# A change to a kernel

A Trainium2 kernel in raw Bass. Each change is traced through the code before it is run; then its result is given, and at the end why.

## The kernel

This version passes the check below. Parts that the changes do not touch are left out, as marked.

~~~python
import concourse.bass as bass
# ... lines 2 to 8 stand in the diff
    def mark(self, ins):
        self.n += 1
        ins.then_inc(self.sem, 1)
        return self.n
    def need(self, n):
        self.eng.wait_ge(self.sem, n)
    def own(self, ins):
        self.need(self.mark(ins))
# ... lines 17 to 25 left out
        self.index, self.first, self.blocks, self.nodes = index, first_block * rows, blocks, blocks * rows
# ... lines 27 to 29 left out
        self.index, self.chunks = index, chunks
        self.first_block, self.blocks = chunks[0].a, chunks[-1].z - chunks[0].a
        self.nodes = sum(c.nodes for c in chunks)
        self.max_tiles = (2 * self.nodes - experts) // tile + experts
class ChunkSems:
    def __init__(self, sem, chunks):
        self.x = [sem(f"s_chunk_x{c.index}") for c in chunks]
        self.stored = [sem(f"s_stored{c.index}") for c in chunks]
        self.lin, self.sum, self.var, self.root, self.scale = (
# ... lines 39 to 52 stand in the diff
def gnn_moe_layer(nc, x, src, dst, edge_w, w_gnn, b_gnn, w_gate, b_gate, w1, b1, w2, b2, out):
    f32, f32r, i32 = mybir.dt.float32, mybir.dt.float32r, mybir.dt.int32
    ACT, ALU, AX = mybir.ActivationFunctionType, mybir.AluOpType, mybir.AxisListType
    N, D = x.shape
    E = src.shape[0]
    X = w_gate.shape[1]
    H = w1.shape[2]
    KD, KH = D // 128, H // 128
    EPS = 1e-5
    NEG = -3.0e38
    P, NB, CB = 125, 25, 5
    NC = NB // CB
    assert P * NB == N
    PA = 112
    T = 256
    TH = T // 128
# ... lines 69 to 72 left out
    GT, WIN = 4, 64
    GE = GT * 128
    NG = -(-E // GE)
    NP = NG // 2
# ... lines 77 to 80 left out
    CHUNKS = []
    for n in CHUNK_BLOCKS[0] + CHUNK_BLOCKS[1]:
        CHUNKS.append(Chunk(len(CHUNKS), CHUNKS[-1].z if CHUNKS else 0, n, P))
    L0 = len(CHUNK_BLOCKS[0])
# ... lines 85 to 103 stand in the diff
        return by_partition(a[c.first - first:c.first - first + c.nodes, :], c.blocks)
    def flat(a):
        return a.rearrange("p a b -> p (a b)")
    SPANS = ((0, PA), (PA, P))
    with ExitStack() as ctx:
        def sb(name, shape, dt=f32, stack=ctx):
            return stack.enter_context(nc.sbuf_tensor(name, shape, dt))
        def pb(name, shape):
            return ctx.enter_context(nc.psum_tensor(name, shape, f32))
        def sem(name):
            return ctx.enter_context(nc.semaphore(name))
        ident = sb("ident", [128, 128])
# ... lines 116 to 121 stand in the diff
        thr = sb("thr", [128, X, TPE])
        thr_w = sb("thr_w", [1, NWIN])
        pad_i = sb("pad_i", [128, TH], i32)
        pad_row = [sb(f"pad_row{s.index}", [128, NH]) for s in SETS]
        node1 = [sb(f"node1_{s.index}", [128, s.blocks]) for s in SETS]
        chunk_end = sb("chunk_end", [1, len(CHUNKS) - 1])
        bias_bc = sb("bias_bc", [128, D])
        bg_bc = sb("bg_bc", [128, X])
# ... lines 130 to 144 left out
        before_i = sb("before_i", [1, 1], i32)
        acc = sb("acc", [128, KD, N + WIN])
        idx_ring = sb("idx_ring", [128, RING], i32)
# ... lines 148 to 174 stand in the diff
        def weight_parts(k):
            return [sb(f"{n}_{k}", shape, f32r) for n, shape in
# ... lines 177 to 182 left out
            e_f, xe_f, we_f = (sb(n, [NG, GE], f32, early) for n in ("e_f", "xe_f", "we_f"))
            base_f = sb("base_f", [NG, 3], f32, early)
# ... lines 185 to 195 stand in the diff
        gat_i = sb("gat_i", [128, TH], i32)
        add_i = sb("add_i", [128, TH], i32)
        ps_h = pb("ps_h", [128, 2, 512])
        ps_o = pb("ps_o", [128, 2, 512])
        ps_y = pb("ps_y", [128, 512])
# ... lines 201 to 208 stand in the diff
        s_dve, s_pool, s_zero_rows, s_go = sem("s_dve"), sem("s_pool"), sem("s_zero_rows"), sem("s_go")
        s_over, s_cuts = sem("s_over"), sem("s_cuts")
        s_var, s_root, s_scale = sem("s_var"), sem("s_root"), sem("s_scale")
        s_rows, s_cols, s_tables, s_b1_t, s_next = sem("s_rows"), sem("s_cols"), sem("s_tables"), sem("s_b1_t"), sem("s_next")
# ... lines 213 to 215 left out
        ch = ChunkSems(sem, CHUNKS)
        sems = [SetSems(sem, s, TH) for s in SETS]
        block = ctx.enter_context(nc.Block())
        def split_steps(x, which):
            w1_hi, w1_lo, w2_hi, w2_lo = parts[x % 2]
# ... lines 221 to 231 stand in the diff
            return a, z, eng.value_load(cuts_i[0:1, 1, i:i + 1], min_val=0, max_val=UMAX - 2)
        @block.sync
        def _(sp):
# ... lines 235 to 277 left out
            for s in SETS:
                first = s.chunks[0].first
# ... lines 280 to 288 stand in the diff
                for e in range(X):
# ... lines 290 to 292 left out
            sp.wait_ge(s_zero_rows, 16)
# ... lines 294 to 296 left out
        def _(pool):
            own = Order(pool, s_pool).own
            def ramp(to, pattern, base=0, step=0):
                own(pool.iota(to, pattern, base=base, channel_multiplier=step, allow_small_or_imprecise_dtypes=True))
# ... lines 301 to 305 left out
            own(pool.affine_select(out=tri[:, :], in_=ones[:, :], compare_op=ALU.is_gt, fill=0.0,
                                   base=0, pattern=[[1, 128]], channel_multiplier=-1))
# ... lines 308 to 313 stand in the diff
            for s in SETS:
                ramp(pad_row[s.index][:, :], [[0, NH // TH], [128, TH]], base=N + 1 - s.chunks[0].first, step=1)
                for c in s.chunks:
                    ramp(node1[s.index][:, c.a - s.first_block:c.z - s.first_block], [[1, c.blocks]],
# ... lines 318 to 333 stand in the diff
            pool.sem_inc(s_const, 1)
            def gather_pair(q, u):
                for h in range(RING // 2):
                    pool.wait_ge(q.idx, u * (RING // 2) + h + 1)
                    pool.sem_inc(s_go, 1)
# ... lines 339 to 351 left out
            for s, q in zip(SETS, sems):
# ... lines 353 to 356 left out
                for h in range(TH):
                    pool.indirect_dma_start(out, bass.IndirectOffsetOnAxis(pad_i[:, h:h + 1], 0),
                                            zeros[:, h, :], None, compute_op=ALU.add).then_inc(q.added[h], 16)
# ... lines 360 to 388 stand in the diff
                                                    ost[:, h, :], None, compute_op=ALU.add).then_inc(q.added[h], 16)
                for h in range(TH):
# ... lines 391 to 400 left out
        def _(act):
# ... lines 402 to 436 left out
            def group(u, j):
                numbers(main, u + 1, u + 1, j)
# ... lines 439 to 444 left out
            def normalise(c):
                act.wait_ge(ch.scale, c.index + 1)
                if c.index >= 2:
# ... lines 448 to 454 stand in the diff
                    act.wait_ge(ch.yt, b + 1)
                    if b >= 2:
                        act.wait_ge(ch.gate, b - 1)
                    nc.scalar.activation(yt_sb[:, b % 2, :, :],
                                         places[b % 2][:, 0:KD * 128].rearrange("q (k p) -> q k p", p=128)[:, :, 0:P],
# ... lines 460 to 480 stand in the diff
                        with act.If(n):
                            if j is None:
# ... lines 483 to 514 stand in the diff
                    nxt = k * X + e + 1
                    first = act.value_load(starts[k][0:1, e:e + 1], min_val=e, max_val=s.max_tiles - 1)
# ... lines 517 to 536 left out
        def _(pe):
# ... lines 538 to 573 left out
            def group(u, j):
                sum_group(main, u, j)
# ... lines 576 to 581 left out
            def linear(c):
                pe.wait_ge(main.acc, COMPLETE[c.index] * 2 + 2)
                if c.index:
                    pe.wait_ge(ch.yt_sb, c.a)
                    pe.wait_ge(ch.logits, c.index)
                v = acc[:, :, c.first:c.first + c.nodes].rearrange("q k (p b) -> q k b p", b=c.blocks)
                for b in range(c.a, c.z):
                    if b >= c.a + 2:
                        pe.wait_ge(ch.sum, b - 1)
                    for m in range(KD):
                        last = nc.tensor.matmul(places[b % 2][0:P, 0:D], v[:, m, b - c.a, :], wn_sb[:, m, :],
                                                start=(m == 0), stop=(m == KD - 1))
                    last.then_inc(ch.lin, 1)
# ... lines 595 to 600 left out
            def turn(c):
                for b in range(c.a, c.z):
                    pe.wait_ge(ch.y, b + 1)
                    if b >= c.a + 2:
                        pe.wait_ge(ch.yt_sb, b - 1)
                    for m in range(KD):
                        last = nc.tensor.transpose(places[b % 2][:, m * 128:m * 128 + P],
                                                   yr[:, c.index % 2, b - c.a, m * 128:(m + 1) * 128], ident[0:P, 0:P])
                    last.then_inc(ch.yt, 1)
# ... lines 610 to 631 stand in the diff
                        with pe.If(n):
                            if j is None:
# ... lines 634 to 679 stand in the diff
                    for h in range(TH):
                        for m in range(KD):
                            last = nc.tensor.transpose(ps_y[:, m * T + h * 128:m * T + (h + 1) * 128],
                                                       yg[:, h, m * 128:(m + 1) * 128], ident[:, :])
                    last.then_inc(q.tile_t, 1)
# ... lines 685 to 723 left out
        def _(dve):
# ... lines 725 to 833 left out
            def group(u, j):
                add_group(main, u, u, j)
                windows(main, u + 1, u + 1, j)
# ... lines 837 to 846 left out
            def residual(c):
                seen = []
                for b in range(c.a, c.z + 2):
                    if b < c.z:
                        dve.wait_ge(ch.lin, b + 1)
                        place = xr[:, c.index % 2, b - c.a, :]
                        V.tensor_tensor(place, places[b % 2][0:P, 0:D], place, ALU.add).then_inc(ch.sum, 1)
                    if c.a < b <= c.z:
                        dve.wait_ge(ch.sum, b)
                        seen.append(mark(V.bn_stats(bn[:, b - 1, :], xr[:, c.index % 2, b - 1 - c.a, :])))
                    if b >= c.a + 2:
                        need(seen[b - 2 - c.a])
                        last = mark(V.bn_aggr(mv[:, b - 2, :], bn[:, b - 2, :]))
                need(last)
# ... lines 861 to 872 stand in the diff
                pairs(done, u)
# ... lines 874 to 892 stand in the diff
                        with dve.If(n):
                            if j is None:
                                pairs(a, z)
                            else:
                                group(a, j)
# ... lines 898 to 903 left out
                    dve.sem_inc(s_cuts, 1)
# ... lines 905 to 1028 stand in the diff
                    first = dve.value_load(starts[k][0:1, e:e + 1], min_val=e, max_val=s.max_tiles - 1)
                    end = dve.value_load(starts[k][0:1, e + 1:e + 2], min_val=e + 1, max_val=s.max_tiles)
# ... lines 1031 to 1036 stand in the diff
                            dve.wait_ge(q.gelu, (g * NQ + j) * 2 + 6)
                            V.tensor_copy(h_hi[:, js, :], h_in).then_inc(q.h_hi, 1)
                            dve.wait_ge(q.h_hi, g * NQ + j + 1)
                            V.tensor_tensor(h_lo[:, js, :], h_in, h_hi[:, js, :].bitcast(f32),
                                            ALU.subtract).then_inc(q.h_split, 1)
# ... lines 1042 to 1046 left out
                            dve.wait_ge(q.added[h], (g + 1) * 16)
                        V.tensor_tensor(ost[:, :, :], ps_o[:, :, 0:D],
# ... lines 1049 to 1055 stand in the diff
_INS = ["x", "src", "dst", "edge_weight", "L0_gnn_weight", "L0_gnn_bias", "L0_ffn_Wg", "L0_ffn_bg",
        "L0_ffn_W1", "L0_ffn_b1", "L0_ffn_W2", "L0_ffn_b2"]
def kernel(**inputs):
# ... lines 1059 to 1063 left out
    for name in _INS:
        a = np.ascontiguousarray(inputs[name])
        arrays[f"in_{name}"] = a
        args.append(nc.dram_tensor(f"in_{name}", a.shape, mybir.dt.from_np(a.dtype), kind="ExternalInput").ap())
    nodes, features = inputs["x"].shape
    args.append(nc.dram_tensor("result", (nodes + PAD_ROWS, features), mybir.dt.float32, kind="ExternalOutput").ap())
    gnn_moe_layer(nc, *args)
    run = run_bass_kernel_spmd(nc, [arrays], core_ids=[0])
    return run.results[0]["result"][:nodes]
~~~

## The check

Each version is built for the chip and then run in the instruction-level simulator with its race detector on. The run must end, and the outputs must be finite and agree with the reference within bounds. A version can fail by a data race, a semaphore race, a deadlock, NaN or inf, wrong values, a read of memory that it has not written, or a refusal by the build. The simulator fills memory that was never written with NaN and refuses most reads of bytes that still belong to an earlier tile.

## Change 1, to the kernel above

~~~diff
--- before.py
+++ after.py
@@ -2,7 +2,7 @@
 from concourse import mybir
 from contextlib import ExitStack
 PAD_ROWS = 256
-CHUNK_BLOCKS = ((3, 3, 3, 3), (5, 5, 3))
+CHUNK_BLOCKS = ((4, 3, 3, 2), (5, 6, 2))
 class Order:
     def __init__(self, eng, sem):
         self.eng, self.sem, self.n = eng, sem, 0
@@ -39,14 +39,16 @@
             sem(f"s_{n}") for n in ("lin", "sum", "chunk_var", "chunk_root", "chunk_scale"))
         self.y, self.yt, self.yt_sb, self.gate, self.logits = (
             sem(f"s_{n}") for n in ("y", "yt", "yt_sb", "gate", "logits"))
+        self.delta, self.exp, self.weights, self.mask, self.rank = (
+            sem(f"s_{n}") for n in ("delta", "exp", "gate_weights", "mask", "rank"))
+        self.onehot, self.onehot_used = sem("s_onehot"), sem("s_onehot_used")
 class SetSems:
     def __init__(self, sem, s, halves):
         def own(what):
             return sem(f"s{s.index}_{what}")
-        self.delta, self.exp, self.mask, self.rank = map(own, ("delta", "exp", "mask", "rank"))
-        self.onehot, self.onehot_used, self.route = map(own, ("onehot", "onehot_used", "route"))
+        self.route = own("route")
         self.tile_in = [own(f"tile_in{h}") for h in range(halves)]
-        self.tile_t, self.y_hi, self.y_split = map(own, ("tile_t", "y_hi", "y_split"))
+        self.tile_t, self.tile_w, self.y_hi, self.y_split = map(own, ("tile_t", "tile_w", "y_hi", "y_split"))
         self.hidden, self.gelu, self.h_hi, self.h_split = map(own, ("hidden", "gelu", "h_hi", "h_split"))
         self.result, self.biased, self.staged, self.index = map(own, ("result", "biased", "staged", "index"))
         self.added = [own(f"added{h}") for h in range(halves)]
@@ -85,19 +87,22 @@
     SETS = [NodeSet(0, CHUNKS[:L0], T, X), NodeSet(1, CHUNKS[L0:], T, X)]
     BM = max(s.blocks for s in SETS)
     CM = max(c.blocks for c in CHUNKS)
-    NH = TH * max(s.max_tiles for s in SETS)
+    TPE = -(-max(s.nodes for s in SETS) // T)
+    CAP = TH * TPE
+    NH = X * CAP
     NHP = NH + 2 * TH
-    TPE = -(-max(s.nodes for s in SETS) // T)
+    NT = max(s.max_tiles for s in SETS) + 2
+    DY = D + X
     assert CHUNKS[-1].z == NB
     RB = 3
     COMPLETE = [-(-((c.first + c.nodes) * E * 100 // N + 36 * 2 * GE) // (200 * GE)) for c in CHUNKS[:-1]] + [NP]
-    DURING = 5
+    DURING = 2
     U0 = COMPLETE[L0 - 1] + DURING
     UMAX = max(U0 + SETS[0].max_tiles, NP) + 2
-    REST = 6
-    assert NP - REST + 1 >= COMPLETE[-2]
+    REST = 8
+    assert NP - REST + 1 >= COMPLETE[L0] and NP - REST + 5 >= COMPLETE[-2]
     xn_d = nc.dram_tensor("xn_d", (N, D), f32, kind="Internal").ap()
-    y_d = [nc.dram_tensor(f"y{s.index}_d", (s.nodes, D), f32, kind="Internal").ap() for s in SETS]
+    y_d = [nc.dram_tensor(f"y{s.index}_d", (s.nodes, DY), f32, kind="Internal").ap() for s in SETS]
     def by_partition(a, blocks):
         return a.rearrange("(p b) d -> p b d", b=blocks)
     def of_chunk(a, c, first=0):
@@ -116,6 +121,8 @@
         iota_w = sb("iota_w", [128, 128])
         iota_x = sb("iota_x", [128, X])
         iota_mx = sb("iota_mx", [128, X])
+        iota_h = sb("iota_h", [128, NH])
+        tile_no = sb("tile_no", [1, NT])
         tri = sb("tri", [128, 128])
         ones = sb("ones", [128, 128])
         zeros = sb("zeros", [128, PAD_ROWS // 128, D])
@@ -148,27 +155,31 @@
         G = sb("G", [128, RING, D])
         S = sb("S", [128, RING, WIN])
         xr = sb("xr", [P, 2, CM, D])
-        yr = sb("yr", [P, 2, CM, D])
+        yr = sb("yr", [P, 2, CM, DY])
         yt_sb = sb("yt_sb", [128, 2, KD, P])
         bn = sb("bn", [P, NB, 6])
         mv = sb("mv", [P, NB, 2])
         ve, sq, nwt, rstd, nmr = (sb(n, [P, NB]) for n in ("ve", "sq", "nwt", "rstd", "nmr"))
-        lg, lg2, cand, oh1, oh2, mask, slotpos, prod, tot = (
-            sb(n, [P, BM, X]) for n in ("lg", "lg2", "cand", "oh1", "oh2", "mask", "slotpos", "prod", "tot"))
-        m1, m2, i1, i2, dl, ex = (sb(n, [P, BM]) for n in ("m1", "m2", "i1", "i2", "dl", "ex"))
-        gw = sb("gw", [P, 2, BM])
-        SHB, SHX = 8, 4
-        scan = [sb(f"scan{k}", [P, SHB + BM, X]) for k in range(2)]
+        lg, lg2, cand, mask, slotpos, wsum = (
+            sb(n, [P, CM, X]) for n in ("lg", "lg2", "cand", "mask", "slotpos", "wsum"))
+        oh, prod = (sb(n, [P, 2, CM, X]) for n in ("oh", "prod"))
+        dl, ex = (sb(n, [P, CM]) for n in ("dl", "ex"))
+        top, ich, gw = (sb(n, [P, 2, CM]) for n in ("top", "ich", "gw"))
+        run = sb("run", [P, BM + 1, X])
+        SHX = 4
         cmp = sb("cmp", [P, X, TPE])
         tl = sb("tl", [P, X])
         scx = [sb(f"scx{k}", [P, SHX + X]) for k in range(2)]
-        pos = sb("pos", [P, 2, BM])
-        pos_i, hi_i, lo_i = (sb(n, [P, 2, BM], i32) for n in ("pos_i", "hi_i", "lo_i"))
-        hi_f, lo_f = (sb(n, [P, 2, BM]) for n in ("hi_f", "lo_f"))
+        short = sb("short", [1, X])
+        grid = sb("grid", [1, X, NT])
+        tcol = sb("tcol", [1, NT])
+        pos = sb("pos", [P, 2, CM])
+        pos_i, hi_i, lo_i = (sb(n, [P, 2, CM], i32) for n in ("pos_i", "hi_i", "lo_i"))
+        hi_f, lo_f, col_f = (sb(n, [P, 2, CM]) for n in ("hi_f", "lo_f", "col_f"))
         padz = sb("padz", [128, NH])
         slot_read = [sb(f"slot_read{s.index}", [128, NHP], i32) for s in SETS]
         slot_add = [sb(f"slot_add{s.index}", [128, NHP], i32) for s in SETS]
-        slot_w = [sb(f"slot_w{s.index}", [128, NHP]) for s in SETS]
+        tile_col = [sb(f"tile_col{s.index}", [1, NT], i32) for s in SETS]
         starts = [sb(f"starts{s.index}", [1, X + 1], i32) for s in SETS]
         w1_raw = sb("w1_raw", [128, KD, H])
         w2_raw = sb("w2_raw", [128, KH, D])
@@ -185,11 +196,12 @@
         parts.append(weight_parts(1))
         with ExitStack() as routing:
             oh_lo = sb("oh_lo", [P, 2, 2, RB, 128], f32, routing)
-            oh_hi = sb("oh_hi", [P, 2, 2, RB, 2, NH], f32, routing)
+            oh_hi = sb("oh_hi", [P, 2, 2, RB, NH], f32, routing)
         hf = sb("hf", [128, 2, 2, T])
         h_hi = sb("h_hi", [128, KH, T], f32r)
         h_lo = sb("h_lo", [128, KH, T], f32r)
-        yg = sb("yg", [128, TH, D])
+        yg = sb("yg", [128, TH, DY])
+        w_next, w_now = (sb(n, [128, TH, X]) for n in ("w_next", "w_now"))
         y_hi = sb("y_hi", [128, KD, T], f32r)
         y_lo = sb("y_lo", [128, KD, T], f32r)
         ost = sb("ost", [128, TH, D])
@@ -201,8 +213,9 @@
         ps_m = pb("ps_m", [128, 512])
         ps_agg = pb("ps_agg", [128, 2, 512])
         ps_b1 = ps_m[:, 256:256 + X * KH]
-        places = (ps_m, ps_y)
+        places = (ps_h[:, 0, :], ps_y)
         ps_gate = ps_o[0:P, 0, :]
+        ps_inv = ps_m[:, 0:NH]
         s_const, s_edge_zero, s_xn_rows, s_xn = sem("s_const"), sem("s_edge_zero"), sem("s_xn_rows"), sem("s_xn")
         s_dst, s_src, s_weights, s_small, s_b1 = sem("s_dst"), sem("s_src"), sem("s_weights"), sem("s_small"), sem("s_b1")
         s_x = [sem(f"s_x{c}") for c in range(NC)]
@@ -221,11 +234,13 @@
             raw, hi, lo = (w1_raw, w1_hi, w1_lo) if which == 1 else (w2_raw, w2_hi, w2_lo)
             raw, hi, lo = (flat(a[:, :, :]) for a in (raw, hi, lo))
             return [(raw[:, c:c + SC], hi[:, c:c + SC], lo[:, c:c + SC]) for c in range(0, KD * H, SC)]
-        BESIDE = {name: (COMPLETE[L0 - 1] + n // 2, n % 2) for n, name in enumerate(
-            ("residual", "scaled", "logits", "first", "second", "scanned", "slots", "step0", "step1", "step2"))}
-        assert 2 * DURING == len(BESIDE)
-        def steps_of(blocks):
-            return [(b, min(b + RB, blocks)) for b in range(0, blocks, RB)]
+        STEPS_OF = []
+        for s in SETS:
+            of_set = [(c, b, min(b + RB, c.blocks)) for c in s.chunks for b in range(0, c.blocks, RB)]
+            for n, (c, lo, hi) in enumerate(of_set):
+                STEPS_OF.append((len(STEPS_OF), c, lo, hi, n == 0, n == len(of_set) - 1))
+        def steps_of(c):
+            return [step for step in STEPS_OF if step[1] is c]
         def cut_of(eng, i):
             a = eng.value_load(cuts_i[0:1, 0, i:i + 1], min_val=0, max_val=UMAX - 2)
             z = eng.value_load(cuts_i[0:1, 0, i + 1:i + 2], min_val=0, max_val=UMAX - 2)
@@ -280,9 +295,12 @@
                 for c in s.chunks:
                     sp.wait_ge(ch.y, c.z)
                     for a, z in SPANS:
-                        rows = (slice(a, z), c.index % 2, slice(0, c.blocks), slice(None))
-                        sp.dma_start(of_chunk(y_d[s.index], c, first)[a:z, :, :], yr[rows]).then_inc(ch.stored[c.index], 16)
-                        sp.dma_start(of_chunk(out, c)[a:z, :, :], xr[rows]).then_inc(ch.stored[c.index], 16)
+                        sp.dma_start(of_chunk(out, c)[a:z, :, :],
+                                     xr[a:z, c.index % 2, 0:c.blocks, :]).then_inc(ch.stored[c.index], 16)
+                    sp.wait_ge(ch.weights, c.index + 1)
+                    for a, z in SPANS:
+                        sp.dma_start(of_chunk(y_d[s.index], c, first)[a:z, :, :],
+                                     yr[a:z, c.index % 2, 0:c.blocks, :]).then_inc(ch.stored[c.index], 16)
                     if c.index + 2 < len(CHUNKS):
                         sp.wait_ge(ch.stored[c.index], 64)
                         load_x(CHUNKS[c.index + 2])
@@ -308,6 +326,8 @@
             ramp(iota_w[:, :], [[1, 128]])
             ramp(iota_x[:, :], [[1, X]])
             ramp(iota_mx[:, :], [[1, X]], base=-X)
+            ramp(iota_h[:, :], [[1, NH]], base=-NH)
+            ramp(tile_no[:, :], [[1, NT]])
             ramp(thr[:, :, :], [[0, X], [T, TPE]])
             ramp(thr_w[:, :], [[WIN, NWIN]])
             ramp(pad_i[:, :], [[128, TH]], base=N, step=1)
@@ -318,16 +338,15 @@
                          base=c.first - s.chunks[0].first + 1, step=c.blocks)
                 own(pool.memset(slot_read[s.index][:, :], 0))
                 own(pool.memset(slot_add[s.index][:, :], 0))
-                own(pool.memset(slot_w[s.index][:, :], 0.0))
             for t in (rel_t, src_t, ew_t):
                 own(pool.memset(t[:, NG:2 * UMAX, :], 0))
             own(pool.memset(base_r[:, NG:2 * UMAX], 0.0))
+            own(pool.memset(run[:, 0, :], 0.0))
             for c in CHUNKS[:-1]:
                 own(pool.memset(chunk_end[:, c.index:c.index + 1], float(c.first + c.nodes)))
             for i in range(REST + 1):
                 own(pool.memset(cut_lo[:, i:i + 1], float(NP - REST + i if i else 0)))
             for k in range(2):
-                own(pool.memset(scan[k][:, 0:SHB, :], 0.0))
                 own(pool.memset(scx[k][:, 0:SHX], 0.0))
             own(pool.memset(zeros[:, :, :], 0.0))
             own(pool.memset(acc[:, :, :], 0.0))
@@ -360,29 +379,32 @@
                 pool.wait_ge(q.route, 1)
                 for c in s.chunks:
                     pool.wait_ge(ch.stored[c.index], 64)
-                def gather(tile, n):
-                    pool.tensor_copy(gat_i[:, :], slot_read[k][:, bass.ds(tile * TH, TH)]).then_inc(q.index, 1)
+                def column(tile):
+                    return pool.value_load(tile_col[k][0:1, bass.ds(tile, 1)], min_val=0, max_val=NH + TH)
+                def gather(col, n):
+                    pool.tensor_copy(gat_i[:, :], slot_read[k][:, bass.ds(col, TH)]).then_inc(q.index, 1)
                     pool.wait_ge(q.index, n)
                     pool.sem_inc(s_go, 1)
                     for h in range(TH):
                         pool.indirect_dma_start(yg[:, h, :], None, y_d[k],
                                                 bass.IndirectOffsetOnAxis(gat_i[:, h:h + 1], 0)).then_inc(q.tile_in[h], 16)
-                gather(0, 1)
-                pool.wait_ge(q.tile_t, 1)
-                gather(1, 2)
+                gather(column(0), 1)
+                pool.wait_ge(q.y_split, 1)
+                gather(column(1), 2)
                 for e in range(X):
                     first = pool.value_load(starts[k][0:1, e:e + 1], min_val=e, max_val=s.max_tiles - 1)
                     end = pool.value_load(starts[k][0:1, e + 1:e + 2], min_val=e + 1, max_val=s.max_tiles)
                     with pool.Fori(first, end) as g:
-                        pool.wait_ge(q.tile_t, g + 2)
-                        gather(g + 2, g * 2 + 3)
+                        col, later = column(g), column(g + 2)
+                        pool.wait_ge(q.y_split, g + 2)
+                        gather(later, g * 2 + 3)
                         if k == 0:
                             gather_pair(main, g + (U0 + 1))
                         for h in range(TH):
                             pool.wait_ge(q.added[h], (g + 1) * 16)
-                        pool.tensor_copy(add_i[:, :], slot_add[k][:, bass.ds(g * TH, TH)]).then_inc(q.index, 1)
+                        pool.tensor_copy(add_i[:, :], slot_add[k][:, bass.ds(col, TH)]).then_inc(q.index, 1)
                         pool.wait_ge(q.index, g * 2 + 4)
-                        pool.wait_ge(q.staged, (g + 1) * TH)
+                        pool.wait_ge(q.staged, (g + 2) * TH)
                         pool.sem_inc(s_go, 1)
                         for h in range(TH):
                             pool.indirect_dma_start(out, bass.IndirectOffsetOnAxis(add_i[:, h:h + 1], 0),
@@ -448,7 +470,7 @@
                     act.wait_ge(ch.stored[c.index - 2], 64)
                 for b in range(c.a, c.z):
                     place = (slice(None), c.index % 2, b - c.a, slice(None))
-                    nc.scalar.activation(yr[place], xr[place], ACT.Identity, bias=nmr[:, b:b + 1],
+                    nc.scalar.activation(yr[place][:, 0:D], xr[place], ACT.Identity, bias=nmr[:, b:b + 1],
                                          scale=rstd[:, b:b + 1]).then_inc(ch.y, 1)
             def copy_turned(c):
                 for b in range(c.a, c.z):
@@ -460,21 +482,26 @@
                                          ACT.Copy).then_inc(ch.yt_sb, 1)
             def chunk_root(c):
                 root(ch.var, ch.root, c.index + 1, c.a, c.z)
+            def exponential(c):
+                act.wait_ge(ch.delta, c.index + 1)
+                nc.scalar.activation(ex[:, 0:c.blocks], dl[:, 0:c.blocks], ACT.Exp).then_inc(ch.exp, 1)
+            def whole_chunk(c, beside):
+                chunk_root(c)
+                beside(0)
+                normalise(c)
+                beside(1)
+                copy_turned(c)
+                beside(2)
+                exponential(c)
+                beside(3)
             done = 0
             for c in SETS[0].chunks:
                 u = COMPLETE[c.index]
                 pairs(done, u)
-                chunk_root(c)
-                group(u, 0)
-                normalise(c)
-                group(u, 1)
-                copy_turned(c)
-                done = u + 1
+                whole_chunk(c, lambda n: group(u + n // 2, n % 2))
+                done = u + 2
             for s, q in zip(SETS, sems):
                 k = s.index
-                def aside(name):
-                    if k == 0:
-                        group(*BESIDE[name])
                 if k == 1:
                     def rest(i, j=None):
                         a, z, n = cut_of(act, i)
@@ -483,32 +510,14 @@
                                 pairs(a, z)
                             else:
                                 group(a, j)
-                    c0, c1, c2 = s.chunks
                     act.wait_ge(s_cuts, 1)
                     rest(0)
-                    chunk_root(c0)
-                    rest(1, 0)
-                    normalise(c0)
-                    rest(1, 1)
-                    copy_turned(c0)
-                    rest(2, 0)
-                    chunk_root(c1)
-                    rest(2, 1)
-                    normalise(c1)
-                    rest(3, 0)
-                    copy_turned(c1)
-                    rest(3, 1)
+                    whole_chunk(s.chunks[0], lambda n: rest(1 + n // 2, n % 2))
+                    rest(3)
                     rest(4)
-                    rest(5)
-                    chunk_root(c2)
-                    normalise(c2)
-                    copy_turned(c2)
-                aside("logits")
-                aside("first")
-                act.wait_ge(q.delta, 1)
-                nc.scalar.activation(ex[:, 0:s.blocks], dl[:, 0:s.blocks], ACT.Exp).then_inc(q.exp, 1)
-                for name in ("second", "scanned", "slots", "step0", "step1", "step2"):
-                    aside(name)
+                    whole_chunk(s.chunks[1], lambda n: rest(5 + n // 2, n % 2))
+                    rest(7)
+                    whole_chunk(s.chunks[2], lambda n: None)
                 act.wait_ge(q.route, 1)
                 act.wait_ge(s_b1_t, 1)
                 for e in range(X):
@@ -610,22 +619,39 @@
                     if b > c.a:
                         gate(c, b - 1)
                 gate(c, c.z - 1)
+            def ranks(c):
+                pe.wait_ge(ch.mask, c.index + 1)
+                mk, n = flat(mask[:, 0:c.blocks, :]), c.blocks * X
+                nc.tensor.matmul(ps_o[0:P, 1, 0:n], tri[0:P, 0:P], mk, start=True, stop=True)
+                nc.tensor.matmul(ps_o[0:P, 1, n:2 * n], ones[0:P, 0:P], mk, start=True, stop=True).then_inc(ch.rank, 1)
+            def slots(c):
+                for n, _, lo, hi, first, last_ in steps_of(c):
+                    pe.wait_ge(ch.onehot, n + 1)
+                    for j in range(2):
+                        for b in range(hi - lo):
+                            last = nc.tensor.matmul(ps_inv, oh_lo[:, n % 2, j, b, :], oh_hi[:, n % 2, j, b, :],
+                                                    start=(first and j == 0 and b == 0),
+                                                    stop=(last_ and j == 1 and b == hi - lo - 1))
+                    last.then_inc(ch.onehot_used, 1)
+            def whole_chunk(c, beside):
+                linear(c)
+                beside(0)
+                beside(1)
+                turn(c)
+                beside(2)
+                ranks(c)
+                beside(3)
+                slots(c)
             done = 0
             for c in SETS[0].chunks:
                 u = COMPLETE[c.index]
                 pairs(done, u)
                 if c.index == 0:
                     pe.wait_ge(s_small, 16 * 5)
-                linear(c)
-                group(u, 0)
-                group(u, 1)
-                turn(c)
-                done = u + 1
+                whole_chunk(c, lambda n: group(u + n // 2, n % 2))
+                done = u + 2
             for s, q in zip(SETS, sems):
-                k, B = s.index, s.blocks
-                def aside(name):
-                    if k == 0:
-                        group(*BESIDE[name])
+                k = s.index
                 if k == 1:
                     def rest(i, j=None):
                         a, z, n = cut_of(pe, i)
@@ -634,46 +660,17 @@
                                 pairs(a, z)
                             else:
                                 group(a, j)
-                    c0, c1, c2 = s.chunks
                     pe.wait_ge(sems[0].biased, end + 1)
                     pe.wait_ge(sems[0].y_split, end + 1)
                     pe.sem_inc(s_over, 1)
                     pe.wait_ge(s_cuts, 1)
                     rest(0)
-                    linear(c0)
-                    rest(1, 0)
-                    rest(1, 1)
-                    turn(c0)
-                    rest(2, 0)
-                    linear(c1)
-                    rest(2, 1)
-                    rest(3, 0)
-                    turn(c1)
-                    rest(3, 1)
+                    whole_chunk(s.chunks[0], lambda n: rest(1 + n // 2, n % 2))
+                    rest(3)
                     rest(4)
-                    rest(5)
-                    linear(c2)
-                    turn(c2)
-                for name in ("logits", "first", "second"):
-                    aside(name)
-                pe.wait_ge(q.mask, 1)
-                mk = flat(mask[:, 0:B, :])
-                nc.tensor.matmul(ps_o[0:P, 0, 0:B * X], tri[0:P, 0:P], mk, start=True, stop=True)
-                nc.tensor.matmul(ps_o[0:P, 1, 0:B * X], ones[0:P, 0:P], mk, start=True, stop=True).then_inc(q.rank, 1)
-                for name in ("scanned", "slots"):
-                    aside(name)
-                ps_inv = ps_m[:, 0:2 * NH]
-                for n, (lo, hi) in enumerate(steps_of(B)):
-                    if n < 3:
-                        aside(f"step{n}")
-                    pe.wait_ge(q.onehot, 3 * n + 3)
-                    for j in range(2):
-                        for b in range(hi - lo):
-                            last = nc.tensor.matmul(ps_inv, oh_lo[:, n % 2, j, b, :],
-                                                    oh_hi[:, n % 2, j, b, :, :].rearrange("p a h -> p (a h)"),
-                                                    start=(n == 0 and j == 0 and b == 0),
-                                                    stop=(hi == B and j == 1 and b == hi - lo - 1))
-                    last.then_inc(q.onehot_used, 1)
+                    whole_chunk(s.chunks[1], lambda n: rest(5 + n // 2, n % 2))
+                    rest(7)
+                    whole_chunk(s.chunks[2], lambda n: None)
                 def transpose_tile(n):
                     for h in range(TH):
                         pe.wait_ge(q.tile_in[h], n * 16)
@@ -861,12 +858,84 @@
                 V.tensor_scalar(ve[:, c.a:c.z], mv[:, c.a:c.z, 1], EPS, None, ALU.add).then_inc(ch.var, 1)
             def chunk_scales(c):
                 scales(ch.root, ch.scale, c.index + 1, c.a, c.z)
-            def logits(c):
+            def bc(a, n):
+                return a.unsqueeze(2).to_broadcast([P, n, X])
+            def bx(a, n):
+                return a.unsqueeze(1).to_broadcast([P, n, X])
+            def choose(logit, j, n):
+                v, cnd = logit[:, 0:n, :], cand[:, 0:n, :]
+                own(V.tensor_reduce(top[:, j, 0:n], v, AX.X, ALU.max))
+                own(V.tensor_tensor(cnd, v, bc(top[:, j, 0:n], n), ALU.is_equal))
+                own(V.scalar_tensor_tensor(out=cnd, in0=cnd, scalar=float(-X), in1=bx(iota_x[0:P, :], n),
+                                           op0=ALU.mult, op1=ALU.add))
+                own(V.tensor_reduce(ich[:, j, 0:n], cnd, AX.X, ALU.min))
+                own(V.tensor_tensor(oh[:, j, 0:n, :], bx(iota_mx[0:P, :], n), bc(ich[:, j, 0:n], n), ALU.is_equal))
+            def choices(c):
+                n = c.blocks
                 dve.wait_ge(ch.gate, c.z)
-                b0 = SETS[c.index >= L0].first_block
-                V.tensor_tensor(lg[:, c.a - b0:c.z - b0, :],
-                                ps_gate[:, 0:c.blocks * X].rearrange("p (b e) -> p b e", e=X),
-                                bg_bc[0:P, :].unsqueeze(1).to_broadcast([P, c.blocks, X]), ALU.add).then_inc(ch.logits, 1)
+                V.tensor_tensor(lg[:, 0:n, :], ps_gate[:, 0:n * X].rearrange("p (b e) -> p b e", e=X),
+                                bx(bg_bc[0:P, :], n), ALU.add).then_inc(ch.logits, 1)
+                dve.wait_ge(ch.logits, c.index + 1)
+                choose(lg, 0, n)
+                own(V.scalar_tensor_tensor(out=lg2[:, 0:n, :], in0=oh[:, 0, 0:n, :], scalar=NEG, in1=lg[:, 0:n, :],
+                                           op0=ALU.mult, op1=ALU.add))
+                choose(lg2, 1, n)
+                V.tensor_tensor(mask[:, 0:n, :], oh[:, 0, 0:n, :], oh[:, 1, 0:n, :], ALU.add).then_inc(ch.mask, 1)
+                V.tensor_tensor(dl[:, 0:n], top[:, 1, 0:n], top[:, 0, 0:n], ALU.subtract).then_inc(ch.delta, 1)
+            def weigh(c):
+                n = c.blocks
+                dve.wait_ge(ch.exp, c.index + 1)
+                own(V.tensor_scalar(dl[:, 0:n], ex[:, 0:n], 1.0, None, ALU.add))
+                own(V.reciprocal(gw[:, 0, 0:n], dl[:, 0:n]))
+                n_g2 = mark(V.tensor_tensor(gw[:, 1, 0:n], ex[:, 0:n], gw[:, 0, 0:n], ALU.mult))
+                V.tensor_tensor(wsum[:, 0:n, :], oh[:, 0, 0:n, :], bc(gw[:, 0, 0:n], n), ALU.mult)
+                need(n_g2)
+                own(V.tensor_tensor(cand[:, 0:n, :], oh[:, 1, 0:n, :], bc(gw[:, 1, 0:n], n), ALU.mult))
+                V.tensor_tensor(yr[:, c.index % 2, 0:n, D:DY], wsum[:, 0:n, :], cand[:, 0:n, :], ALU.add).then_inc(ch.weights, 1)
+            def place(c):
+                n, a = c.blocks, c.a - SETS[c.index >= L0].first_block
+                dve.wait_ge(ch.rank, c.index + 1)
+                rank, tot = (ps_o[0:P, 1, k * n * X:(k + 1) * n * X].rearrange("p (b e) -> p b e", e=X) for k in range(2))
+                for b in range(n):
+                    own(V.tensor_tensor(run[:, a + b + 1, :], run[:, a + b, :], tot[:, b, :], ALU.add))
+                own(V.tensor_tensor(slotpos[:, 0:n, :], run[:, a:a + n, :], rank, ALU.add))
+                own(V.tensor_tensor(prod[:, :, 0:n, :], oh[:, :, 0:n, :],
+                                    slotpos[:, 0:n, :].unsqueeze(1).to_broadcast([P, 2, n, X]), ALU.mult))
+                own(V.tensor_reduce(pos[:, :, 0:n], prod[:, :, 0:n, :], AX.X, ALU.add))
+                own(V.tensor_copy(pos_i[:, :, 0:n], pos[:, :, 0:n]))
+                n_hi = mark(V.tensor_scalar(hi_i[:, :, 0:n], pos_i[:, :, 0:n], 7, None, ALU.arith_shift_right))
+                n_lo = mark(V.tensor_scalar(lo_i[:, :, 0:n], pos_i[:, :, 0:n], 127, None, ALU.bitwise_and))
+                need(n_hi)
+                n_hf = mark(V.tensor_copy(hi_f[:, :, 0:n], hi_i[:, :, 0:n]))
+                need(n_lo)
+                n_lf = mark(V.tensor_copy(lo_f[:, :, 0:n], lo_i[:, :, 0:n]))
+                need(n_hf)
+                n_col = mark(V.scalar_tensor_tensor(out=col_f[:, :, 0:n], in0=ich[:, :, 0:n], scalar=float(CAP),
+                                                    in1=hi_f[:, :, 0:n], op0=ALU.mult, op1=ALU.add))
+                need(n_lf)
+                for m, _, lo, hi, _, _ in steps_of(c):
+                    if m >= 2:
+                        dve.wait_ge(ch.onehot_used, m - 1)
+                    shape = [P, 2, hi - lo, 128]
+                    V.tensor_tensor(oh_lo[:, m % 2, :, 0:hi - lo, :],
+                                    iota_w[0:P, :].unsqueeze(1).unsqueeze(1).to_broadcast(shape),
+                                    lo_f[:, :, lo:hi].unsqueeze(3).to_broadcast(shape), ALU.is_equal)
+                    need(n_col)
+                    for j in range(2):
+                        for b in range(lo, hi):
+                            last = V.tensor_scalar(oh_hi[:, m % 2, j, b - lo, :], iota_h[0:P, :], col_f[:, j, b:b + 1],
+                                                   node1[c.index >= L0][0:P, a + b:a + b + 1], ALU.is_equal, ALU.mult)
+                    last.then_inc(ch.onehot, 1)
+            def whole_chunk(c, beside):
+                residual(c)
+                beside(0)
+                chunk_scales(c)
+                beside(1)
+                choices(c)
+                beside(2)
+                weigh(c)
+                place(c)
+                beside(3)
             done = 0
             for c in SETS[0].chunks:
                 u = COMPLETE[c.index]
@@ -874,19 +943,12 @@
                 if c.index == 0:
                     dve.wait_ge(s_small, 16 * 5)
                     bias(c)
-                residual(c)
-                group(u, 0)
-                chunk_scales(c)
-                group(u, 1)
-                logits(c)
+                whole_chunk(c, lambda n: group(u + n // 2, n % 2))
                 if c.index + 1 < L0:
                     bias(CHUNKS[c.index + 1])
-                done = u + 1
+                done = u + 2
             for s, q in zip(SETS, sems):
                 k, B = s.index, s.blocks
-                def aside(name):
-                    if k == 0:
-                        group(*BESIDE[name])
                 if k == 1:
                     def rest(i, j=None):
                         a, z, n = cut_of(dve, i)
@@ -905,124 +967,45 @@
                     c0, c1, c2 = s.chunks
                     bias(c0)
                     rest(0)
-                    residual(c0)
-                    rest(1, 0)
-                    chunk_scales(c0)
-                    rest(1, 1)
-                    logits(c0)
+                    whole_chunk(c0, lambda n: rest(1 + n // 2, n % 2))
                     bias(c1)
-                    rest(2, 0)
-                    residual(c1)
-                    rest(2, 1)
-                    chunk_scales(c1)
-                    rest(3, 0)
-                    logits(c1)
+                    rest(3)
+                    rest(4)
+                    whole_chunk(c1, lambda n: rest(5 + n // 2, n % 2))
                     bias(c2)
-                    rest(3, 1)
-                    rest(4)
-                    rest(5)
-                    residual(c2)
-                    chunk_scales(c2)
-                    logits(c2)
-                dve.wait_ge(ch.logits, s.chunks[-1].index + 1)
-                def cut(a):
-                    return a[:, 0:B, :] if len(a.shape) == 3 else a[:, 0:B]
-                def bc(a):
-                    return a.unsqueeze(2).to_broadcast([P, B, X])
-                def bx(a):
-                    return a.unsqueeze(1).to_broadcast([P, B, X])
-                def per_block(a):
-                    return a.rearrange("p (b e) -> p b e", e=X)
-                def choose(logit, m, i, oh):
-                    own(V.tensor_reduce(cut(m), cut(logit), AX.X, ALU.max))
-                    own(V.tensor_tensor(cut(cand), cut(logit), bc(cut(m)), ALU.is_equal))
-                    own(V.scalar_tensor_tensor(out=cut(cand), in0=cut(cand), scalar=float(-X), in1=bx(iota_x[0:P, :]),
-                                               op0=ALU.mult, op1=ALU.add))
-                    own(V.tensor_reduce(cut(i), cut(cand), AX.X, ALU.min))
-                    own(V.tensor_tensor(cut(oh), bx(iota_mx[0:P, :]), bc(cut(i)), ALU.is_equal))
-                aside("logits")
-                choose(lg, m1, i1, oh1)
-                aside("first")
-                own(V.scalar_tensor_tensor(out=cut(lg2), in0=cut(oh1), scalar=NEG, in1=cut(lg), op0=ALU.mult, op1=ALU.add))
-                choose(lg2, m2, i2, oh2)
-                V.tensor_tensor(cut(mask), cut(oh1), cut(oh2), ALU.add).then_inc(q.mask, 1)
-                V.tensor_tensor(cut(dl), cut(m2), cut(m1), ALU.subtract).then_inc(q.delta, 1)
-                aside("second")
-                dve.wait_ge(q.rank, 1)
-                ps_rank, ps_tot = per_block(ps_o[0:P, 0, 0:B * X]), per_block(ps_o[0:P, 1, 0:B * X])
-                V.tensor_copy(cut(tot), ps_tot)
-                own(V.tensor_copy(scan[0][:, SHB:SHB + B, :], ps_tot))
-                cur, step = 0, 1
-                while step < B:
-                    a, b = scan[cur], scan[1 - cur]
-                    own(V.tensor_tensor(b[:, SHB:SHB + B, :], a[:, SHB:SHB + B, :], a[:, SHB - step:SHB + B - step, :], ALU.add))
-                    cur, step = 1 - cur, step * 2
-                run = scan[cur]
-                dve.wait_ge(q.exp, 1)
-                n_den = mark(V.tensor_scalar(cut(dl), cut(ex), 1.0, None, ALU.add))
-                chosen = run[:, SHB + B - 1, :]
-                own(V.tensor_tensor(cmp[:, :, :], thr[0:P, :, :], chosen.unsqueeze(2).to_broadcast([P, X, TPE]), ALU.is_lt))
-                n_w1 = mark(V.reciprocal(gw[:, 0, 0:B], cut(dl)))
+                    rest(7)
+                    whole_chunk(c2, lambda n: None)
+                own(V.tensor_tensor(cmp[:, :, :], thr[0:P, :, :], run[:, B, :].unsqueeze(2).to_broadcast([P, X, TPE]), ALU.is_lt))
                 own(V.tensor_reduce(tl[:, :], cmp[:, :, :], AX.X, ALU.add))
-                V.tensor_tensor(gw[:, 1, 0:B], cut(ex), gw[:, 0, 0:B], ALU.mult)
                 own(V.tensor_scalar(scx[0][:, SHX:SHX + X], tl[:, :], 1.0, None, ALU.max))
-                own(V.tensor_tensor(cut(slotpos), run[:, SHB:SHB + B, :], cut(tot), ALU.subtract))
+                V.tensor_scalar(short[:, :], scx[0][0:1, SHX:SHX + X], float(-TH), float(CAP), ALU.mult, ALU.add)
                 cx, step = 0, 1
                 while step < X:
                     a, b = scx[cx], scx[1 - cx]
                     own(V.tensor_tensor(b[:, SHX:SHX + X], a[:, SHX:SHX + X], a[:, SHX - step:SHX + X - step], ALU.add))
                     cx, step = 1 - cx, step * 2
-                before = scx[cx][:, SHX - 1:SHX + X - 1]
                 V.tensor_copy(starts[k][:, :], scx[cx][0:1, SHX - 1:SHX + X])
-                aside("scanned")
-                own(V.tensor_tensor(cut(slotpos), cut(slotpos), ps_rank, ALU.add))
-                own(V.scalar_tensor_tensor(out=cut(slotpos), in0=bx(before), scalar=float(T), in1=cut(slotpos),
-                                           op0=ALU.mult, op1=ALU.add))
-                own(V.tensor_tensor(cut(prod), cut(oh1), cut(slotpos), ALU.mult))
-                n_p = mark(V.tensor_tensor(cut(cand), cut(oh2), cut(slotpos), ALU.mult))
-                V.tensor_reduce(pos[:, 0, 0:B], cut(prod), AX.X, ALU.add)
-                need(n_p)
-                own(V.tensor_reduce(pos[:, 1, 0:B], cut(cand), AX.X, ALU.add))
-                own(V.tensor_copy(pos_i[:, :, 0:B], pos[:, :, 0:B]))
-                V.tensor_scalar(hi_i[:, :, 0:B], pos_i[:, :, 0:B], 7, None, ALU.arith_shift_right)
-                own(V.tensor_scalar(lo_i[:, :, 0:B], pos_i[:, :, 0:B], 127, None, ALU.bitwise_and))
-                V.tensor_copy(hi_f[:, :, 0:B], hi_i[:, :, 0:B])
-                own(V.tensor_copy(lo_f[:, :, 0:B], lo_i[:, :, 0:B]))
-                aside("slots")
-                for n, (lo, hi) in enumerate(steps_of(B)):
-                    if n >= 2:
-                        dve.wait_ge(q.onehot_used, n - 1)
-                    bs, shape = slice(lo, hi), (P, 2, hi - lo)
-                    def bj(a, width):
-                        return a.unsqueeze(3).to_broadcast([*shape, width])
-                    def ramp(width):
-                        return iota_w[0:P, 0:width].unsqueeze(1).unsqueeze(1).to_broadcast([*shape, width])
-                    place = oh_hi[:, n % 2, :, 0:hi - lo, :, :]
-                    n_eq = mark(V.tensor_tensor(place[:, :, :, 1, :], ramp(NH), bj(hi_f[:, :, bs], NH), ALU.is_equal))
-                    V.tensor_tensor(oh_lo[:, n % 2, :, 0:hi - lo, :], ramp(128), bj(lo_f[:, :, bs], 128),
-                                    ALU.is_equal).then_inc(q.onehot, 1)
-                    need(n_eq)
-                    V.tensor_tensor(place[:, :, :, 0, :], place[:, :, :, 1, :],
-                                    node1[k][0:P, bs].unsqueeze(1).unsqueeze(3).to_broadcast([*shape, NH]),
-                                    ALU.mult).then_inc(q.onehot, 1)
-                    V.tensor_tensor(place[:, :, :, 1, :], place[:, :, :, 1, :], bj(gw[:, :, bs], NH),
-                                    ALU.mult).then_inc(q.onehot, 1)
-                    if n < 3:
-                        aside(f"step{n}")
-                dve.wait_ge(q.onehot_used, len(steps_of(B)))
-                own(V.scalar_tensor_tensor(out=padz[:, :], in0=ps_m[:, 0:NH], scalar=0.0, in1=pad_row[k][:, :],
+                own(V.tensor_tensor(grid[:, :, :], tile_no[:, :].unsqueeze(1).to_broadcast([1, X, NT]),
+                                    scx[cx][0:1, SHX:SHX + X].unsqueeze(2).to_broadcast([1, X, NT]), ALU.is_ge))
+                own(V.tensor_tensor(grid[:, :, :], grid[:, :, :], short[:, :].unsqueeze(2).to_broadcast([1, X, NT]), ALU.mult))
+                own(V.tensor_reduce(tcol[:, :], grid[:, :, :].rearrange("p x n -> p n x"), AX.X, ALU.add))
+                V.scalar_tensor_tensor(out=tile_col[k][:, :], in0=tile_no[:, :], scalar=float(TH), in1=tcol[:, :],
+                                       op0=ALU.mult, op1=ALU.add)
+                dve.wait_ge(ch.onehot_used, steps_of(s.chunks[-1])[-1][0] + 1)
+                own(V.scalar_tensor_tensor(out=padz[:, :], in0=ps_inv, scalar=0.0, in1=pad_row[k][:, :],
                                            op0=ALU.is_equal, op1=ALU.mult))
-                V.tensor_copy(slot_w[k][:, 0:NH], ps_m[:, NH:2 * NH])
-                V.tensor_scalar(slot_read[k][:, 0:NH], ps_m[:, 0:NH], -1.0, 0.0, ALU.add, ALU.max)
+                V.tensor_scalar(slot_read[k][:, 0:NH], ps_inv, -1.0, 0.0, ALU.add, ALU.max)
                 own(V.scalar_tensor_tensor(out=slot_add[k][:, 0:NH], in0=padz[:, :], scalar=float(s.chunks[0].first - 1),
-                                           in1=ps_m[:, 0:NH], op0=ALU.add, op1=ALU.add))
+                                           in1=ps_inv, op0=ALU.add, op1=ALU.add))
                 dve.sem_inc(q.route, 1)
                 def split_tile(n):
                     t = flat(y_hi[:, :, :])
                     dve.wait_ge(q.tile_t, n)
+                    V.tensor_copy(w_next[:, :, :], yg[:, :, D:DY]).then_inc(q.tile_w, 1)
                     V.tensor_copy(t, ps_y[:, :]).then_inc(q.y_hi, 1)
                     dve.wait_ge(q.y_hi, n)
                     V.tensor_tensor(flat(y_lo[:, :, :]), ps_y[:, :], t.bitcast(f32), ALU.subtract).then_inc(q.y_split, 1)
+                dve.sem_inc(q.staged, TH)
                 split_tile(1)
                 for e in range(X):
                     nxt = k * X + e + 1
@@ -1031,6 +1014,9 @@
                     if nxt < len(SETS) * X:
                         split_low(nxt, 1)
                     with dve.Fori(first, end) as g:
+                        dve.wait_ge(q.tile_w, g * 2 + 1)
+                        dve.wait_ge(q.staged, (g + 1) * TH)
+                        V.tensor_copy(w_now[:, :, :], w_next[:, :, :]).then_inc(q.tile_w, 1)
                         for j in range(NQ):
                             h_in = hf[:, j % 2, :, :]
                             js = slice(2 * j, 2 * j + 2)
@@ -1049,7 +1035,7 @@
                                         b2_bc[:, e, :].unsqueeze(1).to_broadcast([128, TH, D]), ALU.add).then_inc(q.biased, 1)
                         dve.wait_ge(q.biased, g + 2)
                         for h in range(TH):
-                            V.tensor_scalar(ost[:, h, :], ost[:, h, :], slot_w[k][:, bass.ds(g * TH + h, 1)], None,
+                            V.tensor_scalar(ost[:, h, :], ost[:, h, :], w_now[:, h, e:e + 1], None,
                                             ALU.mult).then_inc(q.staged, 1)
                     if nxt < len(SETS) * X:
                         split_low(nxt, 2)
~~~

### Trace

**Step 1. The hunks, in order.**
- `CHUNK_BLOCKS` becomes (4,3,3,2),(5,6,2). CM goes 5 to 6; the sets keep 12 and 13 blocks.
- Semaphores: delta, exp, mask, rank, onehot and onehot_used move from each set to `ch`; `weights` and a per-set `tile_w` are new.
- NH = X·CAP, NT, DY = D+X, DURING 2, REST 8; `y_d` rows widen.
- New SBUF: `iota_h`, `tile_no`, `oh`, `run`, `short`, `grid`, `tcol`, `tile_col`, `col_f`, `w_next`, `w_now`. `scan` and `slot_w` go; `oh_hi` loses an axis.
- PSUM: `places[0]` moves from `ps_m` to `ps_h` bank 0; `ps_inv` is `ps_m[:,0:NH]`.
- `STEPS_OF` numbers the steps globally.
- SP stores `out` first, then `y_d` after `ch.weights`.
- Pool: new ramps and memset; gather and add columns come from `tile_col`; gathers wait on `y_split`; `staged` is shifted by TH.
- ACT, PE, DVE: routing is done per chunk in `whole_chunk`; weights travel in `yg`.

**Step 2. Chunk schedule.** N = 3125. E is not printed; 50000 is taken for numbers, giving NG 98 and NP 49. Chunk ends at blocks 4,7,10,12,17,23,25 give COMPLETE 9,15,20,24,34,46,49. The assert needs 49-8+1 = 42 ≥ 34 and 46 ≥ 46, which holds. Set 0: each chunk runs groups u and u+1, and `done = u+2` gives 11,17,22,26; U0 = 24+2 = 26. Set 1: the floors `cut_lo` of cuts 0..8 are 0,42,...,49. `rest(7)` reads cuts 7 and 8, the last of REST+1 entries. c0 starts after 42 (needs 34), c1 after `rest(4)` at 46 (needs 46), c2 after 49. All three engines make the same `rest` calls.

**Step 3. Does the interleave deadlock?** PE: linear, b0, b1, turn, b2, ranks, b3, slots. DVE: residual, b0, scales, b1, choices, b2, weigh, place, b3. ACT: root, b0, normalise, b1, copy, b2, exp, b3. DVE b1 needs `ch.root`, given before ACT b0. `choices` needs `ch.gate`, given in PE turn, before b2. `ranks` needs `ch.mask`, set before DVE b2. `weigh` needs `ch.exp`, which needs `ch.delta`, also before b2. `place` needs `ch.rank`, before PE b3. Its loop waits `onehot_used >= m-1`. Set 0 has steps 0,1 | 2 | 3 | 4, and set 1 has 5,6 | 7,8 | 9. Step 2 needs 1 (2 done), step 6 needs 5 (5 done), step 8 needs 7 (7 done), step 9 needs 8. No chunk has three steps, so place never needs its own chunk's slots. No cycle shows; the bodies of `numbers` and `windows` are left out.

**Step 4. Does the persistent `ps_inv` survive?** Its group now stays open across chunks: start only at step 0 or 5, stop at 4 or 9. The Trainium skill's PSUM page says a `first_mm` clears bits over the whole bank. Linear and turn with start=True would destroy the group if they still used `ps_m`; `places = (ps_h[:, 0, :], ps_y)` removes them. Rank goes to `ps_o` bank 1 and gate to bank 0. The other known tenant is `ps_b1` at column 256, whose matmuls are left out. NH with X = 8 is 8·14 = 112, below 256. Set 1's start at step 5 waits `ch.onehot` 6, given after DVE has read set 0's `ps_inv`.

**Step 5. `ps_h` as a place.** Could a hidden matmul overwrite a block still being read? In set 0, gate consumes `yt_sb`, so ACT has left the place before the FFN; gate's own wait is left out, but the routing chain also passes through `ch.logits`. In set 1, `pe.wait_ge(sems[0].biased, end + 1)` lies after the last tile's result, hence after its gelu reads.

**Step 6. Rank arithmetic.** `ich` = e−X; `col_f` = (e−X)·CAP + hi = e·CAP + hi − NH, and `iota_h` has base −NH: equal. `run[:,0]` is memset, `run[a+b+1] = run[a+b] + tot`, each under `own`. `run` has 14 rows and B is 13 at most. Rank within an expert is below 1625, so hi ≤ 12 < 14. `rank` is columns 0..nX (tri) and `tot` the next nX (ones), as PE writes them. Each DVE op has one PSUM operand.

**Step 7. One-hot signalling.** Only the final `oh_hi` instruction increments `ch.onehot`; are `oh_lo` and the earlier pieces covered? The skill's PSUM page gives the VectorE queue as strict FIFO, and the kept lines signal `slot_read` by a later `own` plus `sem_inc`. `need(n_lf)` precedes the `oh_lo` read, `need(n_col)` the `oh_hi` reads. The two pointer scalars are both fp32.

**Step 8. Tile columns.** `short` = CAP − TH·tiles, read from `scx[0]` before the scan rewrites it on the same queue. For n in expert e, tile_col = TH·n + Σ_{x<e} short = e·CAP + TH·(n−start). For n = total+1 it is NH+TH, exactly `max_val`, and reading TH columns ends at NHP, whose tail is memset to 0. Index g+2 ≤ max_tiles+1 < NT. Later `own` calls complete `tile_col` before `route`.

**Step 9. Padding.** Weights of pad slots are no longer zero: they gather row 0 and carry real weights. Their `slot_add` is N+128h+p, unique within a DMA, in the rows dropped by `[:nodes]`. Values are finite.

**Step 10. Weight path.** DVE writes `yr[..., D:DY]` while ACT writes 0:D: disjoint. The slot's old store is finished, since `ch.exp` follows ACT's wait on `stored[c-2] >= 64`. SP does two stores to `out` and two to `y_d`, 64 in all. `ost` row weights: `split_tile(1)` makes tile_w 1; g=0 waits 1, copies (2), split makes 3; g=1 waits 3; general 2g+1. `staged` starts at 2; g=0 waits 2, Pool waits 4 = 2+2; g=1 waits 4, Pool 6. `w_now` is read after the `h_hi` wait on a later DVE op, so its write has landed.

**Step 11. `yg` reuse.** DVE now reads `yg` too. Pool waits `y_split >= g+2`, incremented after the `w_next` copy on the same queue. DVE's split needs only the previous tile's adds, already issued, so the later gate does not block.

**Step 12. Overlay and space.** With X = 8, `oh_lo`+`oh_hi` is 6144+5376 = 11520 B, over `hf` and the h buffers (at least 12288 B if KH ≥ 4), so it stays clear of `yg`. ACT and DVE refill them after `route`, which follows the final `onehot_used`. Growth is near 5 KiB, mostly `xr` and `yr`; the total cannot be formed.

**Step 13. Weighing.** No fault follows from the printed lines. The riskiest new access is the `ps_inv` group held open across other matmuls, closed by the `places` line; next is DVE's read of `yg`, closed by `pool.wait_ge(q.y_split, g + 2)`. The remaining risk is in omitted users of `ps_m` and in space. The forecast is a pass.

Verdict before the run: it passes the check (chance of passing: 81 in 100).

### Result

The version passed the check.

## Why change 1 passed

A near version failed with a data race:

~~~text
RaceCondition: Single-core race (core 0)
WRITE(w_now) without proper synchronization with prior op READ(w_now) which is DVE instruction #673, but this WRITE is only synchronized with DVE instructions through #672.
Prior Instruction I-12230 : DVE TensorScalarPtr wait:S[s0_biased]>=R[DVE_tmp_12086] out=[dt.float32@ost_set:[[512, 128], [1, 256]]] in=[dt.float32@ost_set:[[512, 128], [1, 256]], dt.float32@w_now_set:[[16, 128], [1, 1]]] op0=AluOpType.mult reverse0=False op1=AluOpType.bypass reverse1=False apply_transpose=False is_tensor_scalar_addr=False is_scalar_tensor_tensor=False is_tensor_tensor_scan=False negate_second_output=False  update:S[s0_staged]++1
[cut]
~~~

From that version to this one:

~~~diff
--- before.py
+++ after.py
@@ -405,5 +405,5 @@
                         pool.tensor_copy(add_i[:, :], slot_add[k][:, bass.ds(col, TH)]).then_inc(q.index, 1)
                         pool.wait_ge(q.index, g * 2 + 4)
-                        pool.wait_ge(q.staged, (g + 1) * TH)
+                        pool.wait_ge(q.staged, (g + 2) * TH)
                         pool.sem_inc(s_go, 1)
                         for h in range(TH):
@@ -1006,4 +1006,5 @@
                     dve.wait_ge(q.y_hi, n)
                     V.tensor_tensor(flat(y_lo[:, :, :]), ps_y[:, :], t.bitcast(f32), ALU.subtract).then_inc(q.y_split, 1)
+                dve.sem_inc(q.staged, TH)
                 split_tile(1)
                 for e in range(X):
@@ -1015,4 +1016,5 @@
                     with dve.Fori(first, end) as g:
                         dve.wait_ge(q.tile_w, g * 2 + 1)
+                        dve.wait_ge(q.staged, (g + 1) * TH)
                         V.tensor_copy(w_now[:, :, :], w_next[:, :, :]).then_inc(q.tile_w, 1)
                         for j in range(NQ):
~~~

Most fragile is `w_now`, one buffer rewritten on every trip. The `V.tensor_scalar` pair that scales `ost` reads it at the end of trip g, and `V.tensor_copy(w_now[:, :, :], w_next[:, :, :])` overwrites it at the start of trip g+1.

The near version had only `dve.wait_ge(q.tile_w, g * 2 + 1)` before that copy. Its message names exactly this pair: the READ is DVE #673, a scaling op, and the WRITE is synchronised only through #672. The `tile_w` count says nothing about the scaling reads, whose own increment is `q.staged`.

The passing version adds `dve.wait_ge(q.staged, (g + 1) * TH)`. With TH = 2, `dve.sem_inc(q.staged, TH)` gives 2. Trip 0 waits 2, its two scalings make 4, and trip 1 waits 4, so both reads are complete. The offset is why Pool now waits `(g + 2) * TH`: 4 for tile 0, 6 for tile 1.

The Trainium skill's VectorE page measures only read-after-write there, so harm on a chip from the near version is not established (not run).

The trace in hindsight. Step 10 holds the deciding counts: `staged` 2, 4, 6 and `tile_w` 2g+1 recount correctly. It justified only the write-then-read of `w_now`; it never said that the `staged` wait protects the last trip's reads from the next copy, and step 13 ranked other accesses as riskiest.

Step 11 is false in "needs only the previous tile's adds": tile g+1 is gathered in Pool's trip g-1 before that trip's adds, so at most tile g-2's adds precede it. Its conclusion stands.

Step 9 overstates when it says that pad weights are no longer zero. A pad slot of expert e carries row 0's weight in column e of `yr[..., D:DY]`, which is nonzero only for the two experts that row 0 chose. Its conclusion stands, since the pad rows are dropped and the values are finite.

Step 2 guessed E. X = 8, assumed in steps 4 and 12, fits the message's `w_now_set` row of 16 = TH·X. Steps 3, 4 and 5 leaned on left-out bodies; the pass settles those doubts and the space sum for the checker.

To carry over. When a change adds a single buffer that a DVE loop rewrites each trip, check that something orders the rewrite after the last reader before it, such as a wait on a semaphore raised by that reader or, where the reader is a compute instruction, by a later compute instruction of that reader's engine (or, where the reader is on the DVE too, an explicit drain). If that wait needs an initial credit, recount every other wait on the same semaphore.
